# A change to a kernel

A Trainium2 kernel in raw Bass. Each change is traced through the code before it is run; then its result is given, and at the end why.

## The inputs

From the reference program:

~~~python
kernel_name = 'mk_hybrid_d1_jaxref_r8_d2a28d'
~~~

The reference program's inputs, by name, type and shape:

~~~text
L0_attn_a_x: float32 [32, 256, 128]
L0_attn_a_W_qkv: float32 [384, 128]
L0_attn_a_b_qkv: float32 [384]
L0_attn_a_W_out: float32 [128, 128]
L0_attn_a_b_out: float32 [128]
L0_attn_b_Wq: float32 [128, 128]
L0_attn_b_Wk: float32 [128, 128]
L0_attn_b_Wv: float32 [128, 128]
L0_attn_b_Wp: float32 [128, 128]
L0_attn_b_pos_emb_k: float32 [256, 8]
L0_ffn_gate_w: float32 [32, 128]
L0_ffn_gate_bias: float32 [32]
L0_ffn_w_gate: float32 [32, 64, 128]
L0_ffn_w_up: float32 [32, 64, 128]
L0_ffn_w_down: float32 [32, 128, 64]
L0_ffn_sh_gate: float32 [128, 128]
L0_ffn_sh_up: float32 [128, 128]
L0_ffn_sh_down: float32 [128, 128]
~~~

## The kernel

This version passes the check below. Parts that the changes do not touch are left out, as marked.

~~~python
import concourse.bass as bass
from concourse import mybir
from contextlib import ExitStack
BATCH, T, D = 32, 256, 128
P = 128
HALVES = T // P
H = 16
HD = D // H
TOPK = int(T * 0.3)
NE, NI = 32, 64
EB = NE * NI // P
NBLK = EB + 1
NG, GSZ = 8, NE // 8
# ... lines 14 to 20 left out
EPS = 1e-5
# ... lines 22 to 43 left out
def build(nc, x, W_qkv, b_qkv, W_out, b_out, Wq, Wk, Wv, Wp, pos, gate_w, gate_bias,
# ... lines 45 to 51 left out
    with ctx:
        def sb(name, shape, dt=f32):
            return ctx.enter_context(nc.sbuf_tensor(name, shape, dt))
# ... lines 55 to 58 left out
        xres = sb("xres", [P, BATCH * HALVES, D])
        ident = sb("ident", [P, P])
        ones1 = sb("ones1", [1, P])
# ... lines 62 to 73 left out
        px = sb("px", [P, T + (A - 1) * J])
        mask_h16 = sb("mask_h16", [P, H])
        mask_h8 = sb("mask_h8", [P, HG])
        gwT = sb("gwT", [P, NE])
        gbias = sb("gbias", [P, NE])
# ... lines 79 to 86 stand in the diff
        mv = sb("mv", [P, HALVES, 2])
        vareps = sb("vareps", [P, HALVES])
        rstd = sb("rstd", [P, HALVES])
        xn = sb("xn", [P, HALVES, D])
        xT = sb("xT", [P, T])
# ... lines 92 to 103 left out
        stage = sb_setup("stage", [P, 3, EB, P])
        def transposes_of_weights():
            jobs = []
            for k in range(EB):
# ... lines 108 to 112 left out
        gnat = sb_setup("gnat", [NE, D])
        pnat = sb_setup("pnat", [P, 2, HD])
        pext = sb_setup("pext", [HD, 2 * T + J])
        s_ones = sem("s_ones")
# ... lines 117 to 128 left out
        NWT = 3 * EB + 11
        with nc.Block() as block:
            @block.sync
            def _(sp):
                sp.wait_ge(s_setv, 1)
                for i, w in enumerate((W_qkv[0:P, :], W_qkv[P:2 * P, :], W_qkv[2 * P:3 * P, :], W_out,
                                       Wq, Wk, Wv, Wp, sh_gate, sh_up, sh_down)):
                    sp.dma_start(nat[:, i, :], w).then_inc(s_w, 16)
                sp.dma_start(gnat[:, :], gate_w).then_inc(s_w, 16)
                sp.dma_start(pnat[:, :, :], pos.rearrange("(k p) d -> p k d", p=P)).then_inc(s_w, 16)
                sp.dma_start(bv[:, :], b_qkv[2 * D:3 * D].rearrange("(a n) -> a n", a=1)).then_inc(s_w, 16)
                sp.dma_start(bo[:, :], b_out.rearrange("(a n) -> a n", a=1)).then_inc(s_w, 16)
                sp.dma_start(gbias[:, :], gate_bias.rearrange("(a n) -> a n", a=1).to_broadcast([P, NE])).then_inc(s_w, 16)
                for w in range(2):
                    for g in range(4):
                        sp.dma_start(bqk[PAD32 * g:PAD32 * g + HD, w, :], b_cgd[w, g],
                                     allow_slow_non_contiguous=True).then_inc(s_w, 16)
                sp.dma_start(stage[:, 0], w_gate.rearrange("e i h -> (e i) h").rearrange("(k p) h -> p k h", p=P)).then_inc(s_w, 16)
                sp.dma_start(stage[:, 1], w_up.rearrange("e i h -> (e i) h").rearrange("(k p) h -> p k h", p=P)).then_inc(s_w, 16)
                sp.dma_start(stage[:, 2].rearrange("h k (e i) -> h (k e) i", e=2), w_down.rearrange("e h i -> h e i")).then_inc(s_w, 16)
                for c in range(4):
                    n = BATCH * HALVES // 4
                    sp.dma_start(xres[:, c * n:(c + 1) * n, :], x_dram[:, c * n:(c + 1) * n, :]).then_inc(s_x, 16)
                sp.wait_ge(s_pext, 1)
                for j in range(J):
                    sp.dma_start(px[HD * j:HD * j + HD, :], pext[:, J - 1 - j:J - 1 - j + T + (A - 1) * J]).then_inc(s_px, 16)
                sp.wait_ge(s_px, 16 * J)
                sp.wait_ge(s_x, 16 * 4)
            @block.gpsimd
# ... lines 158 to 165 stand in the diff
                pool.affine_select(out=ident[:, :], in_=ident[:, :], compare_op=ALU.not_equal, fill=1.0, base=0,
# ... lines 167 to 177 stand in the diff
            def _(pe):
                pe.wait_ge(s_const, 1)
                pe.wait_ge(s_w, 16 * 27)
                jobs = ([nat[:, i, :] for i in range(11)]
                        + [stage[:, w, k, :] for w in range(3) for k in range(EB)])
                for n, src in enumerate(jobs):
                    if n % 4 == 0 and n >= 16:
                        pe.wait_ge(s_trc, n // 4 - 3)
                    last = nc.tensor.transpose(bank[(n // 4) % 4][:, (n % 4) * P:(n % 4 + 1) * P], src, ident[:, :])
                    if n % 4 == 3 or n == len(jobs) - 1:
                        last.then_inc(s_tr, 1)
                nc.tensor.transpose(bank[4][:, 0:NE], gnat[:, :], ident[0:NE, 0:NE])
                for k in range(2):
                    last = nc.tensor.transpose(bank[4][0:HD, 64 + k * P:64 + (k + 1) * P], pnat[:, k, :], ident[:, :])
                last.then_inc(s_tr, 1)
            @block.vector
            def _(dve):
                own = Own(dve, sem("set_own"))
                nc.vector.memset(bqk[:, :, :], 0.0).then_inc(s_setv, 1)
                own.link(nc.vector.memset(wqkT[:, :, :, :], 0.0))
                dst = []
                NJ = 11 + 3 * EB
                flat = [wgT, wuT, wdT]
                def put(n, src):
                    if n < 2:
                        nc.vector.tensor_copy((wqT_a, wkT_a)[n][:, :], src)
                        o = wqkT[:, n, :, :].rearrange("p c (g e) -> p (c g) e", g=4)[:, :, 0:HD]
                        return nc.vector.tensor_copy(o, src.rearrange("p (h d) -> p h d", d=HD))
                    o = {2: wvT[:, :], 3: woT[:, :], 4: wqT[:, :], 5: wkT[:, :], 6: wvbT[:, :], 7: wpT[:, :],
                         8: wgT[:, EB, :], 9: wuT[:, EB, :], 10: wdT[:, EB, :]}.get(n)
                    if n == 10:
                        return nc.vector.tensor_scalar(o, src, 0.5, None, ALU.mult)
                    if o is None:
                        o = flat[(n - 11) // EB][:, (n - 11) % EB, :]
                    return nc.vector.tensor_copy(o, src)
                for n in range(NJ):
                    if n % 4 == 0:
                        dve.wait_ge(s_tr, n // 4 + 1)
                    last = put(n, bank[(n // 4) % 4][:, (n % 4) * P:(n % 4 + 1) * P])
                    if n % 4 == 3 or n == NJ - 1:
                        last.then_inc(s_trc, 1)
                dve.wait_ge(s_tr, (NJ + 3) // 4 + 1)
                nc.vector.tensor_copy(gwT[:, :], bank[4][:, 0:NE])
                mid = T - J + (J - 1) - REL
                own.mark(nc.vector.tensor_scalar(pext[:, mid:mid + REL], bank[4][0:HD, 64 + P:64 + 2 * P], 2.0, None, ALU.mult))
                own.link(nc.vector.tensor_scalar(pext[:, mid + REL:mid + 2 * REL], bank[4][0:HD, 64:64 + P], 2.0, None, ALU.mult))
                nc.vector.tensor_copy(pext[:, 0:mid], pext[:, mid:mid + 1].to_broadcast([HD, mid]))
                tail = 2 * T + J - mid - 2 * REL
                nc.vector.tensor_copy(pext[:, mid + 2 * REL:], pext[:, mid + 2 * REL - 1:mid + 2 * REL].to_broadcast([HD, tail])).then_inc(s_pext, 1)
                dve.wait_ge(s_const, 1)
                nc.vector.tensor_tensor(mask_h8[:, :], mask_h16[:, 0:HG], mask_h16[:, HG:H], ALU.add)
                dve.wait_ge(s_trc, (NJ + 3) // 4)
        def norm_dve(dve, own, b, s):
# ... lines 231 to 234 left out
            for h in range(HALVES):
                n = nc.vector.bn_aggr(mv[:, h, :], stats[:, h, :])
            n.then_inc(s["mv"], 1)
            dve.wait_ge(s["rstd"], b + 1)
            for h in range(HALVES):
                n = nc.vector.tensor_scalar(xn[:, h, :], xres[:, bass.ds(b * HALVES + h, 1), :].rearrange("p a d -> p (a d)"),
                                            mv[:, h, 0:1], rstd[:, h:h + 1], ALU.subtract, ALU.mult)
            n.then_inc(s["xn"], 1)
        def norm_pool(pool, own, b, s):
            pool.wait_ge(s["mv"], b + 1)
            own.link(pool.tensor_tensor(vareps[:, :], mv[:, :, 1], eps_t[:, :], ALU.add))
            pool.tensor_tensor(rstd[:, :], vareps[:, :], half_pow[:, :], ALU.pow).then_inc(s["rstd"], 1)
            own.end()
        def sems(tag, names):
            return {n: sem(f"{tag}_{n}") for n in names.split()}
        sctx.close()
        GT = 16
# ... lines 252 to 289 left out
        nxt = ab("nxt", [P, GT])
# ... lines 291 to 301 left out
        s = sems("a", "mv rstd xn m0 m0c m1 m1c var sig scores evac signs u0 u1 u2 thr failed flag okay "
# ... lines 303 to 309 left out
        def wait(eng, sm, v):
            if not (isinstance(v, int) and v <= 0):
                eng.wait_ge(sm, v)
        M0, M1 = misc
        USES = ({"v": 0, "xT": -1, "oT": 2, "q0": -1, "q1": -1, "k0": -1, "k1": -1, "qn": -1},
                {"f0": 1, "n0": 2, "y": 2, "f1": 1, "n1": 1, "ktok": -1, "qtok": -1, "gram": -1, "mom": -1})
        def before(m, b, what):
            order = USES[m]
# ... lines 318 to 327 left out
        def signs(t, what, tiles=GT):
# ... lines 329 to 352 left out
        with nc.Block() as block:
            @block.gpsimd
            def _(pool):
# ... lines 356 to 360 left out
                pool.affine_select(out=mask_bd[:, :, :], in_=mask_bd[:, :, :], compare_op=ALU.is_ge, fill=0.0, base=0,
                                   pattern=[[-HD, H], [0, HD]], channel_multiplier=1).then_inc(s["ini"], 1)
# ... lines 363 to 365 left out
                pool.affine_select(out=mask_bd[:, :, :], in_=mask_bd[:, :, :], compare_op=ALU.is_ge, fill=0.0, base=HD - 1,
                                   pattern=[[HD, H], [0, HD]], channel_multiplier=-1).then_inc(s["ini"], 1)
                def front(b):
                    pool.wait_ge(s["mv"], b + 1)
                    own.link(pool.tensor_tensor(vareps[:, :], mv[:, :, 1], eps_t[:, :], ALU.add))
                    pool.tensor_tensor(rstd[:, :], vareps[:, :], half_pow[:, :], ALU.pow).then_inc(s["rstd"], 1)
# ... lines 372 to 410 left out
            def _(sp):
                sp.dma_start(bnat[:, :], b_qkv[0:D].rearrange("(n a) -> n a", a=1), allow_slow_non_contiguous=True).then_inc(s["inid"], 16)
                sp.dma_start(bq[:, :], b_qkv[0:D].rearrange("(a n) -> a n", a=1)).then_inc(s["inid"], 16)
                sp.wait_ge(s["inid"], 32)
            @block.tensor
            def _(pe):
# ... lines 417 to 422 left out
                def turn_x(b, n):
                    pe.wait_ge(s["xn"], b + 1)
# ... lines 425 to 440 left out
                def queries(n):
                    use0(n)
                    nc.tensor.matmul(M0[:, 0:T], wqT_a[:, :], xT[:, :], start=True, stop=True).then_inc(s["m0"], 1)
# ... lines 444 to 569 left out
            def _(act):
                own = Own(act, s["aown"])
                act.wait_ge(s["inid"], 32)
                def take_x(n):
# ... lines 574 to 576 left out
                    nc.scalar.activation(xTc[:, :], xT[:, :], ACT.Identity, bias=xsum[:, 1:2]).then_inc(s["m0c"], 1)
# ... lines 578 to 605 left out
                def step(t, b, u):
# ... lines 607 to 616 left out
                    if runs(t, 3):
                        wait(act, s["pv"], 8 * (t - 2))
                        nc.scalar.copy(osum[:, :, :].rearrange("p c i -> p (c i)"), O[:, :]).then_inc(s["oc"], 1)
                    def copy_pt(h):
                        wait(act, s["pused"], 8 * (t - 2) + h + 1)
                        wait(act, s["pv"], 8 * (t - 2) + h - 1)
                        nc.scalar.copy(pT[:, h % 2, :, :].rearrange("p t i -> p (t i)"), PT[h % 2][:, :]).then_inc(s["pt"], 1)
# ... lines 624 to 627 left out
                    for h in range(9):
# ... lines 629 to 646 left out
                        if even and h == 3 and runs(bb, 2, BATCH):
                            wait(act, s["m0"], m0_before(bb, "oT") + 1)
                            nc.scalar.copy(oT[:, :], M0[:, 0:T]).then_inc(s["m0c"], 1)
# ... lines 650 to 658 left out
            def _(dve):
# ... lines 660 to 665 left out
                def statistics(b):
# ... lines 667 to 671 left out
                    n.then_inc(s["mv"], 1)
# ... lines 673 to 676 left out
                def normed(b):
                    dve.wait_ge(s["rstd"], b + 1)
                    for h in range(HALVES):
                        n = V.tensor_scalar(xn[:, h, :], xrow(b, h), mv[:, h, 0:1], rstd[:, h:h + 1], ALU.subtract, ALU.mult)
                    n.then_inc(s["xn"], 1)
# ... lines 682 to 687 left out
                def take_g(n):
                    wait(dve, s["m1"], n + 1)
                    V.tensor_tensor(gram[:, :], M1[:, 0:P], mask_bd[:, :, :].rearrange("p h d -> p (h d)"), ALU.mult).then_inc(s["m1c"], 1)
                def take_mom(b, n):
                    wait(dve, s["m1"], n + 1)
                    wait(dve, s["m1c"], n - 1)
                    V.tensor_tensor(prod[:, :, :].rearrange("p n d -> p (n d)"), M1[:, 0:T], qtok[:, :, :].rearrange("p i d -> p (i d)"),
                                    ALU.mult).then_inc(s["m1c"], 1)
# ... lines 696 to 704 left out
                def step(t, b, u):
# ... lines 706 to 722 left out
                    def judge():
                        V.tensor_scalar(fail[:, :], fine[:, z2, :], -1.0, 1.0, ALU.mult, ALU.add).then_inc(s["failed"], 1)
# ... lines 725 to 744 left out
                    def normalise():
# ... lines 746 to 750 left out
                        V.tensor_tensor(onrm[:, :, :].rearrange("p i (h d) -> p i h d", d=HD)[:, :, q:q + 8, :], sums[:, :, :, 0:HD],
                                        rinv8[:, :, :].unsqueeze(3).to_broadcast([P, HALVES, 8, HD]), ALU.mult).then_inc(s["m1c"], 1)
                        wait(dve, s["m1c"], n1 + 1)
                        dve.sem_inc(s["on"], 1)
# ... lines 755 to 762 left out
                    def probabilities(h):
# ... lines 764 to 767 left out
                        for i in range(HALVES):
                            c = 2 * h + i
                            n = V.scalar_tensor_tensor(prob[:, h % 2, i, :], SS[:, z2, c, :], mid[:, z2, c:c + 1], ring[:, h % 4, i, :],
                                                       ALU.is_ge, ALU.mult)
# ... lines 772 to 776 left out
                    for h in range(8):
# ... lines 778 to 780 left out
                        if h == 0 and runs(t, 1):
                            dve.sem_inc(s["gate"], 1)
# ... lines 783 to 792 left out
                        if front and not even:
                            if h in (2, 3, 4):
                                (take_k, take_qr, take_g)[h - 2](m1_before(bb, ("ktok", "qtok", "gram")[h - 2]))
                            elif h == 5:
# ... lines 797 to 802 left out
                    if runs(t, 1):
                        own.need(own.n)
                        n = own.mark(V.tensor_tensor(oh[:, :, :], iota[:, :, :], kk[:, u % 2, :].unsqueeze(2).to_broadcast([P, GT, 15]), ALU.is_equal))
                        probabilities(7)
                        own.need(n)
                        own.link(V.tensor_tensor(pick[:, :, :], oh[:, :, :], L[:, :, 0:15], ALU.mult))
# ... lines 809 to 811 left out
                        own.link(V.tensor_tensor(pick[:, :, :], oh[:, :, :], L[:, :, 1:16], ALU.mult))
                        own.link(V.tensor_reduce(nxt[:, :], pick[:, :, :], AX, ALU.add))
                        own.link(V.tensor_tensor(nxt[:, :], nxt[:, :], mid[:, z1, :], ALU.is_lt))
                        own.link(V.scalar_tensor_tensor(tmp[:, :], mid[:, z1, :], 0.0, nxt[:, :], ALU.is_gt, ALU.mult))
                        own.link(V.tensor_tensor(fine[:, z1, :], fine[:, z1, :], tmp[:, :], ALU.mult))
                    else:
                        probabilities(7)
                    if u == 3:
                        dve.sem_inc(s["gate"], 1)
                        own.end()
                def redo(dve, V, z):
                    slow = Own(dve, s["slow"])
                    any_failed = dve.value_load(flags[0:1, GT:GT + 1], min_val=0, max_val=P)
                    with dve.If(any_failed > 0):
                        for c in range(GT):
                            failed = dve.value_load(flags[0:1, c:c + 1], min_val=0, max_val=P)
                            with dve.If(failed > 0):
# ... lines 829 to 836 left out
                                slow.link(V.tensor_scalar(w, w, GONE_BELOW, -1.0e30, ALU.is_gt, ALU.mult))
                                slow.link(V.tensor_tensor(src, src, w, ALU.add))
                                slow.link(V.memset(mid[:, z, c:c + 1], -1.0e29))
                                dve.sem_clear(s["slow"])
                schedule(dve, step)
        actx.close()
        NBUF = 4
        th = sb("th", [P, 3, T])
# ... lines 845 to 855 stand in the diff
        lo = sb("lo", [P, HALVES * NG, 2])
        m1 = sb("m1", [P, HALVES * NG])
        m2 = sb("m2", [P, HALVES * NG])
        m3 = sb("m3", [P, HALVES * NG])
        gsc = sb("gsc", [P, HALVES, 2 * NG])
        g8 = sb("g8", [P, HALVES, 8])
        gr = sb("gr", [P, HALVES, 2 * NG])
        gm = sb("gm", [P, HALVES, NG])
        comb = sb("comb", [P, HALVES, NE])
        wsum = sb("wsum", [P, HALVES])
        def xrow(b, h):
            if isinstance(b, int):
                return xres[:, b * HALVES + h, :]
            return xres[:, bass.ds(b * HALVES + h, 1), :].rearrange("p a d -> p (a d)")
        def wait(eng, sm, v):
# ... lines 871 to 887 stand in the diff
                with eng.Fori(0, BATCH // 2 - 1) as i:
                    for v in range(2):
                        batch(i * 2 + (1 + v), (1 + v) % 2, True)
                        end()
                batch(BATCH - 1, 1, False)
# ... lines 893 to 895 left out
            with nc.Block() as block:
                @block.gpsimd
                def _(pool):
                    own = Own(pool, s["pown"])
                    def deviation(b):
                        pool.wait_ge(s["mv"], b + 1)
                        own.link(pool.tensor_tensor(vareps[:, :], mv[:, :, 1], eps_t[:, :], ALU.add))
                        pool.tensor_tensor(rstd[:, :], vareps[:, :], half_pow[:, :], ALU.pow).then_inc(s["rstd"], 1)
                    deviation(0)
# ... lines 905 to 918 stand in the diff
                        wait(pe, s["gm"], products(b, e) - 2 if e >= 2 else products(b, e) - 1)
                        g = GU[e % 3]
                        nc.tensor.matmul(g[:, 0:T], wgT[:, e, :], xTf[:, par, :], start=True, stop=True)
                        nc.tensor.matmul(g[:, T:2 * T], wuT[:, e, :], xTf[:, par, :], start=True, stop=True).then_inc(s["gu"], 1)
                    def turn_x(b, n):
                        pe.wait_ge(s["xn"], b + 1)
                        wait(pe, s["mc"], n)
                        for h in range(HALVES):
                            last = nc.tensor.transpose(M[:, h * P:(h + 1) * P], xn[:, h, :], ident[:, :])
                        last.then_inc(s["m"], 1)
                    def router(par, n):
                        pe.wait_ge(s["mc"], n)
                        for h in range(HALVES):
                            last = nc.tensor.matmul(M[:, h * NE:(h + 1) * NE], xTf[:, par, h * P:(h + 1) * P], gwT[:, :], start=True, stop=True)
                        last.then_inc(s["m"], 1)
                    def turn_shares(b, n):
# ... lines 935 to 947 stand in the diff
                            wait(pe, s["yused"], b - 1)
                        if e < EB:
                            pe.wait_ge(s["hid"], EB * b + e + 1)
                        else:
                            pe.wait_ge(s["gm"], products(b, e) + 1)
                        src = hid[:, e % NBUF, :] if e < EB else g_m[:, NBUF, :]
                        for h in range(HALVES):
                            last = nc.tensor.matmul(Y[par][h][:, 0:D], src[:, h * P:(h + 1) * P], wdT[:, e, :],
                                                    start=(e == 0), stop=(e == NBLK - 1))
                        last.then_inc(s["lg"], 1)
                    turn_x(0, 0)
                    router(0, 1)
# ... lines 960 to 966 stand in the diff
                            if e == SLOT["cT"] and more:
                                turn_shares(b + 1, use(b, "cT"))
                            if e + 2 < NBLK:
                                up(b, e + 2, par)
                            elif more:
                                up(b + 1, e + 2 - NBLK, nxt)
                            for w in uses(b, e, more):
                                n = use(b, w)
                                if w == "xT":
# ... lines 976 to 985 stand in the diff
                                down(b - 1, NBLK - 1, nxt)
                        if not more:
                            down(b, NBLK - 1, par)
                    all_batches(pe, batch, lambda: None)
                @block.scalar
                def _(act):
                    def tanh(b, e):
                        act.wait_ge(s["gu"], products(b, e) + 1)
                        nc.scalar.activation(th[:, e % 3, :], GU[e % 3][:, 0:T], ACT.Tanh, scale=0.5).then_inc(s["th"], 1)
                    def take(b, par, w, n):
                        act.wait_ge(s["m"], n + 1)
                        if w == "xT":
# ... lines 998 to 1016 stand in the diff
                                take(b + 1, 1 - par, "cT", use(b, "cT"))
                            if e + 2 < NBLK:
                                tanh(b, e + 2)
# ... lines 1020 to 1030 stand in the diff
                    own = Own(dve, s["own"])
                    V = nc.vector
                    V.memset(gsc[:, :, :], GONE)
                    def statistics(b):
                        dve.sem_inc(s["gate"], 1)
# ... lines 1036 to 1038 left out
                        for h in range(HALVES):
                            n = V.bn_aggr(mv[:, h, :], stats[:, h, :])
                        n.then_inc(s["mv"], 1)
                    def normed(b):
                        dve.wait_ge(s["rstd"], b + 1)
                        for h in range(HALVES):
                            n = V.tensor_scalar(xn[:, h, :], xrow(b, h), mv[:, h, 0:1], rstd[:, h:h + 1], ALU.subtract, ALU.mult)
                        n.then_inc(s["xn"], 1)
                    def router(b, n_rt):
                        q = sc_[:, :, :].rearrange("p h (g k two) -> p (h g) k two", k=2, two=2)
                        by_group = sc_[:, :, :].rearrange("p h (g k) -> p h g k", k=GSZ)
                        def sigmoid():
                            dve.wait_ge(s["mc"], n_rt + 1)
                            return [V.tensor_scalar(sg[:, :, :], sg[:, :, :], 0.5, 0.5, ALU.mult, ALU.add)]
                        def share(h):
                            return V.scalar_tensor_tensor(comb[:, h, :], comb[:, h, :], GONE_BELOW, sg[:, h, :], ALU.is_le, ALU.mult,
                                                          accum_out=wsum[:, h:h + 1])
                        H2 = range(HALVES)
                        return [
                            sigmoid,
                            lambda: [V.tensor_tensor(sc_[:, :, :], sg[:, :, :], gbias[:, :].unsqueeze(1).to_broadcast([P, HALVES, NE]), ALU.add)],
# ... lines 1060 to 1070 left out
                            lambda: [V.tensor_scalar(gm[:, :, :], gr[:, :, 0:NG], GONE_BELOW, None, ALU.is_le)],
                            lambda: [V.tensor_tensor(by_group, by_group, gm[:, :, :].unsqueeze(3).to_broadcast([P, HALVES, NG, GSZ]), ALU.mult)],
                            lambda: [V.tensor_scalar(sc_[:, :, :], sc_[:, :, :], 0.0, None, ALU.add)],
                            lambda: [V.max(g8[:, h, :], sc_[:, h, :]) for h in H2],
                            lambda: [V.match_replace(comb[:, h, :], g8[:, h, :], sc_[:, h, :], GONE) for h in H2],
                            lambda: [share(h) for h in H2],
# ... lines 1077 to 1086 stand in the diff
                            own.need(own.n)
                        for i in f():
                            own.mark(i)
                    def done():
                        own.need(own.n)
                        dve.sem_inc(s["comb"], 1)
                    statistics(0)
                    normed(0)
                    for f in router(0, 1):
# ... lines 1096 to 1102 stand in the diff
                            n = V.tensor_tensor(xrow(b, h), xrow(b, h), Y[par][h][:, 0:D], ALU.add)
                        n.then_inc(s["yused"], 1)
                    def batch(b, par, more):
                        steps = router(b + 1, use(b, "rt")) if more else []
                        at = 0
                        for e in range(NBLK):
                            def some(k):
                                nonlocal at
                                if e >= FIRST:
                                    for _ in range(k):
                                        if at < len(steps):
                                            run(steps[at])
                                            at += 1
                            some(1)
                            g = GU[e % 3]
                            dve.wait_ge(s["th"], products(b, e) + 1)
                            wait(dve, s["gm"], products(b, e) - 1)
                            n = own.mark(V.scalar_tensor_tensor(g_s[:, e % 3, :], th[:, e % 3, :], 1.0, g[:, 0:T], ALU.add, ALU.mult))
                            some(1)
                            own.need(n)
                            if e < EB:
                                wait(dve, s["hid"], EB * b + e - 3)
                            else:
                                wait(dve, s["lg"], NBLK * b)
                            V.tensor_tensor(g_m[:, e % NBUF if e < EB else NBUF, :], g_s[:, e % 3, :], g[:, T:2 * T], ALU.mult).then_inc(s["gm"], 1)
# ... lines 1128 to 1134 stand in the diff
                                steps, at = [], 0
                            if e == 2 and not (isinstance(b, int) and b == 0):
                                add_y(b - 1, 1 - par)
                    all_batches(dve, batch, own.end)
                    add_y(BATCH - 1, 1)
                    dve.wait_ge(s["yused"], BATCH)
# ... lines 1141 to 1153 left out
        s = sems("b", "mv rstd xn m0 m0c m1 m1c q1 scores smax nmax exp pused pt pv on yused ini own pown gate")
# ... lines 1155 to 1160 left out
        SLOT0 = {"xT'": 5, "qk'": 6, "oT": 6, "v'": 7}
        SLOT1 = {"r5": 0, "r6": 2, "r7": 4, "y": 7, "r0'": 8, "r1'": 9, "r2'": 10, "r3'": 12, "r4'": 14}
        FIRST0, FIRST1 = 3, 5
        def use(slots, first, b, what):
            static = isinstance(b, int)
            order = [w for w in slots if not (static and (b == 0 and w in ("oT", "y") or b == BATCH - 1 and w[-1] == "'"))]
            return first + len(slots) * b - (0 if static and b == 0 else 1) + order.index(what)
        def batches(eng, batch, end):
            batch(0, 0, False, True)
            end()
            with eng.Fori(0, BATCH // 2 - 1) as i:
# ... lines 1172 to 1174 left out
            batch(BATCH - 1, 1, True, False)
            end()
        LAST0 = use(SLOT0, FIRST0, BATCH - 1, "oT") + 1
        LAST1 = use(SLOT1, FIRST1, BATCH - 1, "y") + 1
        with nc.Block() as block:
            @block.gpsimd
            def _(pool):
                own = Own(pool, s["pown"])
                def deviation(b):
                    pool.wait_ge(s["mv"], b + 1)
                    own.link(pool.tensor_tensor(vareps[:, :], mv[:, :, 1], eps_t[:, :], ALU.add))
                    pool.tensor_tensor(rstd[:, :], vareps[:, :], half_pow[:, :], ALU.pow).then_inc(s["rstd"], 1)
                    own.end()
                deviation(0)
                with pool.Fori(0, BATCH - 1) as b:
                    deviation(b + 1)
            @block.tensor
            def _(pe):
                def turn_x(b, n):
                    pe.wait_ge(s["xn"], b + 1)
                    wait(pe, s["m0c"], n)
                    for h in range(HALVES):
                        last = nc.tensor.transpose(M0[:, h * P:(h + 1) * P], xn[:, h, :], ident[:, :])
# ... lines 1198 to 1267 left out
                def batch(b, par, prev, more):
                    for u in range(PAIRS):
# ... lines 1270 to 1287 left out
                        if u == PAIRS // 2 - 2:
                            pe.wait_ge(s["m1c"], use(SLOT1, FIRST1, b, "r7") + 1)
                        if u == PAIRS - 2 and more:
                            pe.wait_ge(s["m1c"], use(SLOT1, FIRST1, b, "r3'") + 1)
                            pe.wait_ge(s["q1"], b + 2)
                            pe.wait_ge(s["m0c"], use(SLOT0, FIRST0, b, "v'") + 1)
# ... lines 1294 to 1303 left out
            def _(act):
                def take(par, w, n):
                    act.wait_ge(s["m0"], n + 1)
                    if w == "xT'":
                        i = nc.scalar.copy(xTb[:, :], M0[:, 0:T])
                    elif w == "qk'":
                        nc.scalar.copy(kTb[:, par, :], M0[:, T:2 * T])
                        i = nc.scalar.copy(qTb[:, :], M0[:, 0:T])
                    elif w == "v'":
                        i = nc.scalar.copy(vaug[:, par, :, :, 0:HD].rearrange("p t h d -> p (t h) d"),
                                           M0[:, 0:T].rearrange("p (n d) -> p n d", d=HD))
                    else:
                        i = nc.scalar.copy(oT[:, :], M0[:, 0:T])
                    i.then_inc(s["m0c"], 1)
                act.wait_ge(s["ini"], 1)
                take(0, "xT'", 0)
                take(0, "qk'", 1)
                take(0, "v'", 2)
                def batch(b, par, prev, more):
                    for u in range(PAIRS):
                        act.wait_ge(s["nmax"], PAIRS * b + u + 1)
                        wait(act, s["pused"], PAIRS * b + u - 1)
                        for i in range(2):
                            last = nc.scalar.activation(prob[:, u % 2, i, :], S[u % 2][:, i * T:(i + 1) * T], ACT.Exp,
                                                        bias=nb[:, u % 2, i:i + 1], scale=SCALE_B)
                        last.then_inc(s["exp"], 1)
                        for w in [w for w, at in SLOT0.items() if at == u]:
                            if prev if w == "oT" else more:
                                take(1 - par, w, use(SLOT0, FIRST0, b, w))
                batches(act, batch, lambda: None)
                take(0, "oT", LAST0)
            @block.vector
            def _(dve):
# ... lines 1337 to 1339 left out
                V.tensor_copy(wqrep[:, :, :].rearrange("p h (j d) -> p h j d", d=HD),
                              wqT[:, :].rearrange("p (h d) -> p h d", d=HD).unsqueeze(2).to_broadcast([P, H, J, HD])).then_inc(s["ini"], 1)
                def statistics(b):
                    dve.sem_inc(s["gate"], 1)
# ... lines 1344 to 1348 left out
                    n.then_inc(s["mv"], 1)
                def normed(b):
                    dve.wait_ge(s["rstd"], b + 1)
                    for h in range(HALVES):
                        n = V.tensor_scalar(xn[:, h, :], xrow(b, h), mv[:, h, 0:1], rstd[:, h:h + 1], ALU.subtract, ALU.mult)
                    n.then_inc(s["xn"], 1)
                def mask(r, n):
                    dve.wait_ge(s["m1"], n + 1)
                    V.tensor_tensor(q2[:, :, 2 * r:2 * r + 2, :].rearrange("p a h j -> p h a j"),
                                    M1[:, :].rearrange("p (h a j) -> p h a j", h=2, a=A),
                                    mask_h16[:, :].unsqueeze(1).unsqueeze(1).to_broadcast([P, 2, A, J]), ALU.mult).then_inc(s["m1c"], 1)
                def by_head(par, n):
                    dve.wait_ge(s["m0c"], n + 1)
                    V.tensor_tensor(q1[:, par, :, :, :], qTb[:, :].rearrange("p (a j) -> p a j", j=J).unsqueeze(2).to_broadcast([P, A, HG, J]),
                                    mask_h8[:, :].unsqueeze(1).unsqueeze(3).to_broadcast([P, A, HG, J]), ALU.mult).then_inc(s["q1"], 1)
# ... lines 1364 to 1369 left out
                def normalise(b):
                    dve.wait_ge(s["pv"], 4 * b + 4)
                    own.link(V.reciprocal(rinv[:, :], o_all[:, :, HD]))
                    V.tensor_tensor(onrm[:, :, :].rearrange("p i (h d) -> p (i h) d", d=HD), o_all[:, :, 0:HD],
                                    rinv[:, :].unsqueeze(2).to_broadcast([P, HALVES * H, HD]), ALU.mult).then_inc(s["on"], 1)
# ... lines 1375 to 1385 left out
                def batch(b, par, prev, more):
                    for u in range(PAIRS):
# ... lines 1388 to 1390 left out
                        V.tensor_scalar(nb[:, u % 2, :], mxb[:, u % 2, :], -SCALE_B, None, ALU.mult).then_inc(s["nmax"], 1)
# ... lines 1392 to 1418 left out
        with nc.Block() as block:
            @block.sync
            def _(sp):
                for c in range(4):
                    n = BATCH * HALVES // 4
                    sp.dma_start(out_dram[:, c * n:(c + 1) * n, :], xres[:, c * n:(c + 1) * n, :]).then_inc(s_out, 16)
                sp.wait_ge(s_out, 16 * 4)
# ... lines 1426 to 1444 left out
~~~

## The check

Each version is built for the chip and then run in the instruction-level simulator with its race detector on. The run must end, and the outputs must be finite and agree with the reference within bounds. A version can fail by a data race, a semaphore race, a deadlock, NaN or inf, wrong values, a read of memory that it has not written, or a refusal by the build. The simulator fills memory that was never written with NaN and refuses most reads of bytes that still belong to an earlier tile.

## Change 1, to the kernel above

~~~diff
--- before.py
+++ after.py
@@ -79,8 +79,6 @@
         wgT = sb("wgT", [P, NBLK, P])
         wuT = sb("wuT", [P, NBLK, P])
         wdT = sb("wdT", [P, NBLK, P])
-        sel = sb("sel", [3 * NE, EB, P], bf16)
-        ident16 = sb("ident16", [P, P], bf16)
         half_pow = sb("half_pow", [P, HALVES])
         eps_t = sb("eps_t", [P, HALVES])
         stats = sb("stats", [P, HALVES, 6])
@@ -158,8 +156,7 @@
             def _(pool):
                 one = [
                     pool.memset(ident[:, :], 0.0), pool.memset(mask_h16[:, :], 1.0),
-                    pool.memset(sel[:, :, :], 0.0), pool.memset(half_pow[:, :], -0.5), pool.memset(eps_t[:, :], EPS),
-                    pool.memset(ones1[:, :], 1.0),
+                    pool.memset(half_pow[:, :], -0.5), pool.memset(eps_t[:, :], EPS),
                 ]
                 one[-1].then_inc(s_ones, 1)
                 pool.wait_ge(s_ones, 1)
@@ -167,11 +164,8 @@
                                    pattern=[[-1, P]], channel_multiplier=1)
                 pool.affine_select(out=mask_h16[:, :], in_=mask_h16[:, :], compare_op=ALU.is_ge, fill=0.0, base=0,
                                    pattern=[[-HD, H]], channel_multiplier=1)
-                for k in range(3):
-                    pool.affine_select(out=sel[:, :, :], in_=sel[:, :, :], compare_op=ALU.not_equal, fill=1.0, base=-k * NE,
-                                       pattern=[[-2, EB], [-1, 2], [0, NI]], channel_multiplier=1).then_inc(s_ones, 1)
-                    pool.wait_ge(s_ones, k + 2)
-                pool.tensor_copy(ident16[:, :], ident[:, :])
+                pool.memset(ones1[:, :], 1.0).then_inc(s_ones, 1)
+                pool.wait_ge(s_ones, 2)
                 pool.affine_select(out=mask_h16[:, :], in_=mask_h16[:, :], compare_op=ALU.is_ge, fill=0.0, base=HD - 1,
                                    pattern=[[HD, H]], channel_multiplier=-1).then_inc(s_const, 1)
             @block.tensor
@@ -845,11 +839,9 @@
         g_s = sb("g_s", [P, 3, T])
         g_m = sb("g_m", [P, NBUF + 1, T])
         hid = sb("hid", [P, NBUF, T])
-        cbs = sb("cbs", [P, NBUF, 2 * T])
+        cbs = sb("cbs", [P, 2, EB, T])
         xTf = sb("xTf", [P, 2, T])
-        combT = sb("combT", [3 * NE, 2, T], bf16)
-        pieces = sb("pieces", [P, HALVES, 3, NE], bf16)
-        rest = sb("rest", [P, HALVES, NE])
+        combT = sb("combT", [NE, T])
         sg = sb("sg", [P, HALVES, NE])
         sc_ = sb("sc_", [P, HALVES, NE])
         hi = sb("hi", [P, HALVES * NG, 2])
@@ -871,17 +863,19 @@
             if not (isinstance(v, int) and v <= 0):
                 eng.wait_ge(sm, v)
         def experts(tag):
-            s = sems(tag, "mv rstd xn m mc gu th gm hid lg comb yused own pown gate")
+            s = sems(tag, "mv rstd xn m mc gu th gm hid lg comb yused own pown gate shw cb")
+            shares = nc.dram_tensor(f"{tag}_shares", (2, NE, T), f32, kind="Internal").ap()
             GU = bank[0:3]
             M = bank[3]
             Y = (bank[4:6], bank[6:8])
-            SLOT = {"p1": 0, "p2": 1, "p3": 3, "xT": 4, "p4": 5, "rt": 6, "p5": 7, "p6": 9, "p7": 11, "cT": 15, "p0": 16}
-            AHEAD = ("xT", "rt", "cT", "p0")
+            SLOT = {"xT": 2, "rt": 3, "cT": 11}
+            FIRST, EACH = 4, 3
+            CHUNK = 4
+            LOADS = 32 * EB // CHUNK
             def use(b, what):
-                order = [w for w in SLOT if not (isinstance(b, int) and b == BATCH - 1 and w in AHEAD)]
-                return 4 + len(SLOT) * b + order.index(what)
+                return 3 + len(SLOT) * b + list(SLOT).index(what)
             def uses(b, e, more):
-                return [w for w, at in SLOT.items() if at == e and (more or w not in AHEAD)]
+                return [w for w, at in SLOT.items() if at == e and more]
             def all_batches(eng, batch, end):
                 batch(0, 0, True)
                 end()
@@ -905,14 +899,30 @@
                     own.end()
                     def batch(b, par, more):
                         for e in range(EB):
-                            pool.wait_ge(s["mc"], 4 + len(SLOT) * b if e < 2 else use(b, f"p{e // 2}") + 1)
+                            if e % CHUNK == 0:
+                                pool.wait_ge(s["cb"], LOADS * b + 32 * (e // CHUNK + 1))
                             wait(pool, s["lg"], NBLK * b + e - 3 if e >= NBUF else NBLK * b + e - 4)
                             pool.wait_ge(s["gm"], products(b, e) + 1)
                             pool.tensor_tensor(hid[:, e % NBUF, :], g_m[:, e % NBUF, :],
-                                               cbs[:, e // 2 % NBUF, e % 2 * T:(e % 2 + 1) * T], ALU.mult).then_inc(s["hid"], 1)
+                                               cbs[:, par, e, :], ALU.mult).then_inc(s["hid"], 1)
                             if e == 1 and more:
                                 deviation(b + 1)
                     all_batches(pool, batch, own.end)
+                @block.sync
+                def _(sp):
+                    for b in range(BATCH):
+                        sp.wait_ge(s["mc"], 3 if b == 0 else use(b - 1, "cT") + 1)
+                        sp.dma_start(shares[b % 2], combT[:, :]).then_inc(s["shw"], 16)
+                        sp.wait_ge(s["shw"], 16 * (b + 1))
+                        if b >= 2:
+                            sp.wait_ge(s["hid"], EB * (b - 1))
+                        for c in range(EB // CHUNK):
+                            for two in range(2):
+                                k = slice(c * CHUNK, (c + 1) * CHUNK)
+                                sp.dma_start(cbs[two * NI:(two + 1) * NI, b % 2, k, :],
+                                             shares[b % 2].rearrange("(o k two) t -> two o k t", o=1, two=2)[two, :, k, :]
+                                             .to_broadcast([NI, CHUNK, T])).then_inc(s["cb"], 16)
+                    sp.wait_ge(s["cb"], LOADS * BATCH)
                 @block.tensor
                 def _(pe):
                     def up(b, e, par):
@@ -935,13 +945,7 @@
                         pe.wait_ge(s["comb"], b + 1)
                         pe.wait_ge(s["mc"], n)
                         for h in range(HALVES):
-                            last = nc.tensor.matmul(M[0:3 * NE, h * P:(h + 1) * P], pieces[:, h, :, :].rearrange("p k e -> p (k e)"), ident16[:, :],
-                                                    start=True, stop=True)
-                        last.then_inc(s["m"], 1)
-                    def spread(par, k, n):
-                        pe.wait_ge(s["mc"], n)
-                        for i in range(2):
-                            last = nc.tensor.matmul(M[:, i * T:(i + 1) * T], sel[:, 2 * k + i, :], combT[:, par, :], start=True, stop=True)
+                            last = nc.tensor.transpose(M[0:NE, h * P:(h + 1) * P], comb[:, h, :], ident[:, :])
                         last.then_inc(s["m"], 1)
                     def down(b, e, par):
                         if e == 0:
@@ -960,7 +964,6 @@
                     up(0, 0, 0)
                     up(0, 1, 0)
                     turn_shares(0, 2)
-                    spread(0, 0, 3)
                     def batch(b, par, more):
                         nxt = 1 - par
                         for e in range(NBLK):
@@ -976,10 +979,6 @@
                                     turn_x(b + 1, n)
                                 elif w == "rt":
                                     router(nxt, n)
-                                elif w == "p0":
-                                    spread(nxt, 0, n)
-                                elif w != "cT":
-                                    spread(par, int(w[1]), n)
                             if e >= 1:
                                 down(b, e - 1, par)
                             elif not (isinstance(b, int) and b == 0):
@@ -998,19 +997,15 @@
                             i = nc.scalar.copy(xTf[:, par, :], M[:, 0:T])
                         elif w == "rt":
                             i = nc.scalar.activation(sg[:, :, :].rearrange("p h e -> p (h e)"), M[:, 0:HALVES * NE], ACT.Tanh, scale=0.5)
-                        elif w == "cT":
-                            i = nc.scalar.copy(combT[:, par, :], M[0:3 * NE, 0:T])
                         else:
-                            k = int(w[1])
-                            wait(act, s["hid"], EB * b + 2 * k - 6)
-                            i = nc.scalar.copy(cbs[:, k % NBUF, :], M[:, :])
+                            wait(act, s["shw"], 16 * b)
+                            i = nc.scalar.copy(combT[:, :], M[0:NE, 0:T])
                         i.then_inc(s["mc"], 1)
                     take(0, 0, "xT", 0)
                     take(0, 0, "rt", 1)
                     tanh(0, 0)
                     tanh(0, 1)
                     take(0, 0, "cT", 2)
-                    take(0, 0, "p0", 3)
                     def batch(b, par, more):
                         for e in range(NBLK):
                             if e == SLOT["cT"] and more:
@@ -1020,11 +1015,8 @@
                             elif more:
                                 tanh(b + 1, e + 2 - NBLK)
                             for w in uses(b, e, more):
-                                if w in AHEAD:
-                                    if w != "cT":
-                                        take(b + 1, 1 - par, w, use(b, w))
-                                else:
-                                    take(b, par, w, use(b, w))
+                                if w != "cT":
+                                    take(b + 1, 1 - par, w, use(b, w))
                     all_batches(act, batch, lambda: None)
                 @block.vector
                 def _(dve):
@@ -1077,10 +1069,6 @@
                             lambda: [V.tensor_scalar(wsum[:, :], wsum[:, :], 1e-20, None, ALU.add)],
                             lambda: [V.reciprocal(wsum[:, :], wsum[:, :])],
                             lambda: [V.tensor_scalar(comb[:, h, :], comb[:, h, :], wsum[:, h:h + 1], 0.5 * ROUTED_SCALE, ALU.mult, ALU.mult) for h in H2],
-                            lambda: [V.tensor_copy(pieces[:, :, 0, :], comb[:, :, :])],
-                            lambda: [V.tensor_tensor(rest[:, :, :], comb[:, :, :], pieces[:, :, 0, :], ALU.subtract)],
-                            lambda: [V.tensor_copy(pieces[:, :, 1, :], rest[:, :, :])],
-                            lambda: [V.tensor_tensor(pieces[:, :, 2, :], rest[:, :, :], pieces[:, :, 1, :], ALU.subtract)],
                         ]
                     def run(f):
                         if own.n:
@@ -1096,7 +1084,6 @@
                         run(f)
                     done()
                     own.end()
-                    FIRST, EACH = 8, 4
                     def add_y(b, par):
                         dve.wait_ge(s["lg"], NBLK * (b + 1))
                         for h in range(HALVES):
@@ -1128,7 +1115,7 @@
                             some(EACH - 2)
                             if more and e == 0:
                                 statistics(b + 1)
-                            if more and e == 3:
+                            if more and e == 1:
                                 normed(b + 1)
                             if at == len(steps) and at:
                                 done()
~~~

### Trace

1. Hunks, in order.
- `sel` and `ident16` are removed.
- Pool setup: the `ones1` memset moves between the two `mask_h16` selects and becomes increment 2 of `s_ones`.
- `cbs` becomes `[P, 2, EB, T]`, and `combT` becomes fp32 `[NE, T]`. `pieces` and `rest` go.
- `experts` gains semaphores `shw` and `cb` and a DRAM tensor `shares`. `SLOT` becomes xT 2, rt 3, cT 11. `FIRST, EACH = 4, 3`.
- Pool reads `cbs[:, par, e, :]` after a wait on `cb`.
- A new SP program stores `combT` and loads `cbs`.
- PE: `turn_shares` becomes a transpose into `M[0:NE]`, and `spread` goes.
- ACT: `take` loses the `p` cases and gains a wait on `shw`.
- DVE: four router steps go, and `normed` moves to e == 1.

2. Setup. The memsets end with `eps_t` incrementing `s_ones` to 1. The first `mask_h16` select follows, then `pool.memset(ones1[:, :], 1.0).then_inc(s_ones, 1)` and `pool.wait_ge(s_ones, 2)`. Does 2 cover the select? Each Q7 core runs its own share in order, and the memset completes only when all cores have finished, so the select's share on every core precedes it. Only Pool increments `s_ones` in the printed lines. Closed.

3. Sizes. `cbs` goes from 8192 to 2·16·256·4 = 32768 bytes per partition. The removals are `sel` 4096, `ident16` 256, `pieces` 384 and `rest` 256. `combT` stays at 1024 bytes. Net growth is 19584 bytes. The phase total includes unseen allocations and cannot be formed.

4. Operands. `nc.tensor.transpose(M[0:NE, h * P:(h + 1) * P], comb[:, h, :], ident[:, :])` takes a 128×32 fp32 input and gives a 32×128 output, with a 128-row identity. Two of them fill 256 columns of one bank. ACT copies `M[0:NE, 0:T]` to `combT`, 32×256. Legal.

5. DMA shapes. `shares[b % 2]` is `[32, 256]`. The rearrangement gives `[2, 1, 16, 256]`, and indexing gives `[1, 4, 256]`, broadcast to `[64, 4, 256]`. The destination `cbs[two * 64:(two + 1) * 64, b % 2, k, :]` is `[64, 4, 256]`. Block k holds expert 2k on partitions 0–63 and expert 2k+1 on 64–127, which agrees with the `(e i)` weight layout. Values agree.

6. `mc` numbers. The start makes 3 increments (xT, rt, cT). `use(0, "xT")` = 3, rt 4, cT 5. SP waits 3 for b = 0 and 6 for b = 1, and in general `use(b - 1, "cT") + 1` = 3b + 3. For b = 31 this is 96, and 3 + 31·3 = 96. Consistent.

7. `combT` reuse. ACT writes batch b+1's copy after `wait(act, s["shw"], 16 * b)` with b+1 as the argument, so 16(b+1) covers stores 0..b. SP has one store in flight and waits `16 * (b + 1)` before its loads. No ambiguity on `shw`.

8. Deadlock question on the schedule. At e = 11 PE waits `comb` b+2. Router steps number at most about 22: two shown, at most eleven on the omitted lines, six more, then three. Three per block from e = 4 give 21 by the end of e = 10 and 24 by the end of e = 11. DVE at e = 11 needs tanh 11, which ACT did at e = 9 from PE's `up` at e = 9. `done()` is reached without PE's e = 11 product. At e = 2 PE waits `xn`, which comes from DVE at e = 1, via `mv` at e = 0 and Pool's `deviation` after hid 1. Pool's hid 1 needs `cb` for that batch, whose loads depend on cT of the preceding batch. No cycle is visible.

9. `comb` and `sg` reuse. DVE rewrites `comb` in the next batch only after `dve.wait_ge(s["mc"], n_rt + 1)`, which follows the previous cT take and hence the transpose. ACT rewrites `sg` after that cT, which followed `comb`. Closed.

10. `cb` counting. Each chunk has two DMAs of +16, so 32 per chunk; four chunks make 128 = `LOADS`. For b = 0 Pool waits 32, 64, 96, 128 at e = 0, 4, 8, 12. For b = 1 it waits 160 first; the last is 4096, as SP's final wait. Totals match, so no hang.

11. Which increments meet the wait for 32? SP issues all eight loads of a batch in a row: the inner loops contain only `sp.dma_start(...).then_inc(s["cb"], 16)` and no wait. All eight share `cb` and can be in flight together. The Trainium skill's DMA page states that a DMA spreads over engines that finish independently, and that with two DMAs in flight on one semaphore a wait for the earlier count can pass on the later one's completions. It asks for one semaphore per in-flight slot. Here `cb` ≥ 32 can be made of chunk 0's first half plus part of chunk 1, with `cbs[64:128, 0, 0:4, :]` not landed. Pool then multiplies `g_m` by missing bytes.

12. Does another line order them? Pool's other waits before each product are `lg` and `gm`, which concern PE and DVE. `shw` orders only the store before the loads. Queue order on SP does not order the completions of these loads among themselves. For b = 0 the wait at 128 is the full total unless batch 1's loads have begun. SP for b = 1 waits `mc` ≥ 6, reached when ACT takes cT at e = 11; PE at that point has done `down` only to block 9. That leaves chunk 3 of batch 0 possibly unlanded when batch 1's loads add to `cb`. Thus even the fourth wait is not exclusive. The waits at 32, 64 and 96 are ambiguous in every batch.

13. By contrast, the shown setup waits take full totals: `s_w` 27·16 with 11+1+1+1+1+1+8+3 = 27 DMAs, `s_px` 16·J, `s_x` 64, `inid` 32. The partial wait is new in this change.

14. Double-buffer reuse. The load of batch b overwrites `cbs[b % 2]` after `sp.wait_ge(s["hid"], EB * (b - 1))`, which counts all of batch b−2's products. Pool's readers are covered. The `shares[b % 2]` rewrite comes earlier, after the cT of batch b−1, by which time PE has waited on hid of batch b−2; but completion of the b−2 loads is known only through the ambiguous `cb`.

15. Weighing. Values, shapes, counts and the schedule hold. The fault met first is the partial wait on `cb` at e = 0 of batch 0: several unordered DMA increments can meet it, so a semaphore race is expected, with an unordered read of `cbs` behind it. A pass remains possible only if completions on one queue are treated as ordered, which the skill denies.

Verdict before the run: it fails with a semaphore race (chance of passing: 22 in 100).

### Result

The version failed with a semaphore race.

~~~text
SemaphoreRace: Pool (I-20037) waits for semaphore $162 f1_cb >= 32, which can be met by SP (I-20384) (incremented it to 16), SP (I-20385) (incremented it to 32) and also by SP (I-20389) (incremented it to 96), SP (I-20390) (incremented it to 112): on hardware the wait may pass after either.
~~~

## Trying a fix

Steps 11 and 12 found it: Pool's `f1_cb >= 32` is met by I-20384 and I-20385, or by I-20389 and I-20390, counted to 96 and 112. Each chunk needs its own semaphore, and `SP` must await every chunk before the next batch, which also covers step 14's `shares`.

~~~diff
--- before.py
+++ after.py
@@ -864,5 +864,5 @@
                 eng.wait_ge(sm, v)
         def experts(tag):
-            s = sems(tag, "mv rstd xn m mc gu th gm hid lg comb yused own pown gate shw cb")
+            s = sems(tag, "mv rstd xn m mc gu th gm hid lg comb yused own pown gate shw cb0 cb1 cb2 cb3")
             shares = nc.dram_tensor(f"{tag}_shares", (2, NE, T), f32, kind="Internal").ap()
             GU = bank[0:3]
@@ -872,5 +872,4 @@
             FIRST, EACH = 4, 3
             CHUNK = 4
-            LOADS = 32 * EB // CHUNK
             def use(b, what):
                 return 3 + len(SLOT) * b + list(SLOT).index(what)
@@ -901,5 +900,5 @@
                         for e in range(EB):
                             if e % CHUNK == 0:
-                                pool.wait_ge(s["cb"], LOADS * b + 32 * (e // CHUNK + 1))
+                                pool.wait_ge(s[f"cb{e // CHUNK}"], 32 * b + 32)
                             wait(pool, s["lg"], NBLK * b + e - 3 if e >= NBUF else NBLK * b + e - 4)
                             pool.wait_ge(s["gm"], products(b, e) + 1)
@@ -922,6 +921,7 @@
                                 sp.dma_start(cbs[two * NI:(two + 1) * NI, b % 2, k, :],
                                              shares[b % 2].rearrange("(o k two) t -> two o k t", o=1, two=2)[two, :, k, :]
-                                             .to_broadcast([NI, CHUNK, T])).then_inc(s["cb"], 16)
-                    sp.wait_ge(s["cb"], LOADS * BATCH)
+                                             .to_broadcast([NI, CHUNK, T])).then_inc(s[f"cb{c}"], 16)
+                        for c in range(EB // CHUNK):
+                            sp.wait_ge(s[f"cb{c}"], 32 * (b + 1))
                 @block.tensor
                 def _(pe):
~~~

Each chunk semaphore gets exactly 32 per batch, and the next batch's increments come after SP has seen the full count, so Pool's wait has one meaning. The new SP waits depend only on loads already issued, so they add no cycle. Three more semaphores per `experts` call should fit, as `f1_cb` is number 162 of the 256 on the core, of which some are reserved. The remaining risk is a fault in the new schedule or in left-out lines that the first stop hid. Chance of passing: 80 in 100.

The patched version passed the check.

The run confirms one semaphore per chunk together with SP's waits; it was not run on a chip. The fault is cured. SP's per-batch waits may be more order than needed, since the store's full count on `shw` may already show the earlier loads landed. So "`SP` must await every chunk before the next batch" claims more than the run tested. They give up issuing the next store while loads are in flight.

## Why change 1 failed

The deciding rule is on the Trainium skill's DMA page: DMAs in flight that share a semaphore fill each other's counts, and issue order on a queue does not order completions. By that page a chip can read stale shares, so this is harm (not run).

Before the change ACT wrote `cbs` and raised `mc` by one after each copy. One engine working in order made those increments, so a partial count named its copies.

The trace in hindsight. Step 11 decided it. Its pairing of chunk 0's first half with part of chunk 1 was an example; the message pairs the sixth and seventh loads, of chunks 2 and 3.

Recounted: 128 per batch, 160 for the first wait of b = 1, 4096 in all, 27 DMAs on `s_w`, 96 on `mc`, 19584 bytes of growth. Step 8 rests partly on omitted router lines; the passing run settles its deadlock doubt and step 3's space doubt.

Step 12's second fault, batch b+1's loads counting before batch b's chunk 3 has landed, is not settled, and neither is step 14's doubt about `shares`. Both take `shw` to order only the store before the loads. By the DMA page an increment lands only after every earlier write of its DMA engine, so the store's full count may also show that the earlier batch's loads have landed. The patched version waits for those loads outright, so its run does not tell whether the wait was needed.

To carry over. When several DMAs are issued back to back on one semaphore and a consumer waits for a partial total, check whether later DMAs' increments can supply that count; queue order does not exclude it. With a semaphore per chunk, check also that the next round's loads cannot start before the wait is met or the loads that it counts have landed.
